# A change to a kernel

A Trainium2 kernel in raw Bass. Each change is traced through the code before it is run; then its result is given, and at the end why.

## The inputs

From the reference program:

~~~python
kernel_name = 'mk_cond_resid_d4_seqx_r8_e43b29'
~~~

The reference program's inputs, by name, type and shape:

~~~text
x: float32 [64, 32, 512]
itok_B_0_15: int32 [64]
itok_B_0_7: int32 [64]
itok_Bx16_0_63: int32 [64, 16]
itok_B_207_1644: int32 [64]
L0_cond_weights: float32 [16, 32, 32]
L1_cond_W: float32 [512, 512]
L1_cond_Wr: float32 [8, 512]
L1_cond_A: float32 [8, 16, 512]
L1_cond_B: float32 [8, 512, 16]
L2_cond_weights: float32 [16, 32, 32]
L3_cond_Wq: float32 [4096, 512]
L3_cond_Wk: float32 [1024, 512]
L3_cond_Wv: float32 [1024, 512]
L3_cond_Wo: float32 [512, 4096]
L3_cond_q_norm_w: float32 [128]
L3_cond_k_norm_w: float32 [128]
L3_cond_k_cache: float32 [64, 32, 8, 128]
L3_cond_v_cache: float32 [64, 32, 8, 128]
~~~

## The kernel

This version passes the check below. Parts that the changes do not touch are left out, as marked.

~~~python
from contextlib import ExitStack
import concourse.bass as bass
from concourse import mybir
from concourse.alu_op_type import AluOpType as ALU
F32, F16, BF16 = mybir.dt.float32, mybir.dt.float16, mybir.dt.bfloat16
I32, U32 = mybir.dt.int32, mybir.dt.uint32
ACT = mybir.ActivationFunctionType
AX = mybir.AxisListType
SP = mybir.EngineType.SP
RMAX = bass.bass_isa.ReduceOp.max
ds = bass.ds
P = 128
B, S, D = 64, 32, 512
BT = P // S
NT = B // BT
# ... lines 16 to 18 left out
ER = E * R
ROUTE = E + ER
HD, HQ, HK = 128, 32, 8
REP = HQ // HK
PAGES, PS, NPP = 64, 32, 16
L = PS * NPP
LK = L + S
LC = L // P
# ... lines 27 to 32 stand in the diff
HALF = HD // 2
HALVES = ROT * HB
PG = HK * 2 * PS
EPS = 1e-6
SCALE = float(HD) ** -0.5
# ... lines 38 to 48 left out
WC = 1024
# ... lines 50 to 52 left out
def after(eng, sem, value):
    if not isinstance(value, int) or value > 0:
        eng.wait_ge(sem, value)
# ... lines 56 to 60 left out
    step(v.tensor_scalar(out=pow2[:, cols].bitcast(I32), in0=mag[:, cols].bitcast(I32), scalar1=EXPONENT,
                         scalar2=None, op0=ALU.bitwise_and))
    step(v.reciprocal(up[:, cols], pow2[:, cols]))
    step(v.tensor_scalar(out=up[:, cols], in0=up[:, cols], scalar1=TOP, scalar2=None, op0=ALU.mult))
    step(v.tensor_scalar(out=down[:, cols], in0=pow2[:, cols], scalar1=1.0 / TOP, scalar2=None, op0=ALU.mult))
# ... lines 66 to 72 stand in the diff
    if n == 1:
        return v.tensor_scalar(out=c[:, 0:1], in0=c[:, 0:1], scalar1=TINY, scalar2=None, op0=ALU.max)
    if n == 2:
        return v.tensor_scalar(out=c[:, 1:2].bitcast(I32), in0=c[:, 0:1].bitcast(I32), scalar1=EXPONENT,
# ... lines 77 to 88 left out
NO = 4
def store_buffers(ot1):
    lent = ot1[:, :, :, :].rearrange("p a h c -> p (a h c)")
    return ([lent[:, i * 2 * D:(i + 1) * 2 * D].bitcast(F16) for i in range(NO)],
            lent[:, NO * 2 * D:NO * 2 * D + 3 * NKV].rearrange("p (a m) -> p a m", a=3))
def store_new_keys(sp, t, j, src, kn_d, stored):
    w = PG // KB
    dst = kn_d[ds(t * BT, BT), :, j * w:(j + 1) * w].rearrange("b p c -> p b c")
    sp.dma_start(dst, src.rearrange("p (b c) -> p b c", b=BT)).then_inc(stored, 16)
def store_new_values(sp, t, vp, vn_d, stored):
    for r, part in enumerate((0, 1, 2, 0)):
        sp.dma_start(vn_d[r, ds(t * P, P), :], vp[:, part, :]).then_inc(stored, 16)
def load_row_scales(sp, b, row_scale, rs_d, loaded):
    for h in range(HB):
        sp.dma_start(row_scale[h * S:(h + 1) * S, :], rs_d[ds(b * S, S), h * HK:(h + 1) * HK]).then_inc(loaded, 16)
# ... lines 104 to 111 stand in the diff
        page_row[0:1, ds(b * NPP + half * (NPP // 2), NPP // 2)], engines=(SP,), min_val=0,
        max_val=PAGES - 1, skip_runtime_bounds_check_because="page numbers are below PAGES")[1]
# ... lines 114 to 122 stand in the diff
            load_page(sp, half * (NPP // 2) + j, page, keys, k_d, loaded)
def load_fresh(sp, b, fresh, vn_d, loaded):
    for r in range(BT):
        sp.dma_start(fresh[r * S:(r + 1) * S, :, :].rearrange("p h c -> p (h c)"),
                     vn_d[r, ds(b * S, S), :]).then_inc(loaded, 16)
def conditional_residual(nc, x, per_row, lens, pages, mixers, lin_t, route_t, b_t, w_t, wo_t, q_norm, k_norm,
                         k_t, v_rows, inv_freq, out):
    x_v = x.rearrange("(t b) s d -> t (b s) d", b=BT)
    out_v = out.rearrange("(t b) s d -> t (b s) d", b=BT)
    x3_d = nc.dram_tensor("x3_scratch", (NT, P, D), F32).ap()
    k_d = nc.dram_tensor("k_parts", (PAGES, P, PG), F16).ap()
    v_d = nc.dram_tensor("v_parts", (PAGES * PS, HK * 2 * HD), F16).ap()
# ... lines 135 to 141 stand in the diff
    with whole:
        def keep(name, shape, dt):
            return whole.enter_context(nc.sbuf_tensor(name, shape, dt))
        ident = keep("ident", [P, P], F32)
        ident16 = keep("ident16", [P, P], F16)
# ... lines 147 to 152 left out
        oscale = keep("oscale", [P, 1], F32)
        v_idx = keep("v_idx", [P, B * LC], I32)
        lens_f = keep("lens_f", [P, B], F32)
        iota = keep("iota", [P, L], F16)
        w = keep("w", [P, WN, KD, 2, WC], F16)
        ROOM = (NPP + 1) * HK * 2 * PS + HK * 2 * P + EV * HK * 2 * HD + HK * HD + 4 * NPP
        room = keep("room", [P, ROOM], F16)
        rscale = [keep(f"rscale{i}", [P, HK], F32) for i in range(2)]
# ... lines 161 to 190 left out
        values1 += [take([HK, 2, HD], F16) for _ in range(LC - EV)]
        values0 += [take([HK, 2, HD], F16) for _ in range(LC - EV)]
        wo_here = columns[:, half:2 * half].rearrange("p (h two d) -> p h two d", two=2, d=D)
        samples = ((keys0, keys1), (query0, query1), (values0, values1), (fresh0, fresh1), rscale, page0)
        ot1 = keep("ot1", [P, 2, HQ, P], BF16)
        inv = [keep(f"inv{i}", [P, HALVES], F32) for i in range(2)]
        out_q = [whole.enter_context(nc.semaphore(f"stored_heads{i}")) for i in range(4)]
        v_out, rs_out = (whole.enter_context(nc.semaphore(s)) for s in ("stored_values", "stored_scales"))
        stores = (out_q, v_out, rs_out)
        early, early_values = (whole.enter_context(nc.semaphore(s)) for s in ("early_samples", "early_values"))
        ab = ExitStack()
        with ab:
            def mid(name, shape, dt):
                return ab.enter_context(nc.sbuf_tensor(name, shape, dt))
# ... lines 205 to 212 left out
            xcol = [mid(f"xcol{i}", [P, 12], F32) for i in range(2)]
            xh = mid("xh", [P, D], F16)
            xl = mid("xl", [P, D], F16)
            xt0 = mid("xt0", [P, KD, 2, P], F16)
# ... lines 217 to 224 stand in the diff
    with ctx:
        def sb(name, shape, dt):
            return ctx.enter_context(nc.sbuf_tensor("mix_" + name, shape, dt))
        def sem(name):
            return ctx.enter_context(nc.semaphore("mix_" + name))
        NSRC = 8
# ... lines 231 to 234 left out
        blocks = sb("blocks", [P, BT, S], F32)
# ... lines 236 to 239 left out
        low = sb("low", [ER, D], F32)
        lent = ot1[:, :, :, :].rearrange("p a h c -> p (a h c)").bitcast(F32)
# ... lines 242 to 263 left out
        turns = ring[1][:, 0:NT * HALF].rearrange("p (t c) -> p t c", t=NT)
# ... lines 265 to 280 left out
        ps = [ctx.enter_context(nc.psum_tensor(f"mix_ps{j}", [P, D], F32)) for j in range(TI)]
# ... lines 282 to 293 left out
        margin, shares, routed, gated, h_turned, hg_t, experts, two, last_mix, three = (sem(s) for s in (
# ... lines 295 to 313 left out
        PARTS = ((0, 0, 0), (0, 0, 2), (3, 4, 3), (3, 4, 1))
# ... lines 315 to 318 left out
        def _(sp):
            def load_scan(q):
                src = sources[q // NSRC][q % NSRC]
                sp.dma_start(ring[q % 2][:, :].rearrange("p (n m) -> p n m", m=src.shape[2]), src
                             ).then_inc(ring_in[q % 2], 16)
            def store(g):
                for j in range(TI):
                    sp.wait_ge(three, g * TI + j + 1)
                    sp.dma_start(x3_d[g * TI + j], xc[j][:, :]).then_inc(stored, 16)
# ... lines 328 to 335 left out
            sp.dma_start(lens_i[:, :], lens.rearrange("(o b) -> o b", o=1).to_broadcast([P, B])).then_inc(inputs, 16)
# ... lines 337 to 341 left out
            sp.dma_start(low[:, :], b_t).then_inc(kept, 16)
# ... lines 343 to 350 left out
            for g in range(NG):
# ... lines 352 to 370 left out
                if g == 2:
                    sp.wait_ge(stored, TI * 16)
                    for i in range(2):
                        sp.dma_start(x3[i][:, :], x3_d[i]).then_inc(x3_in, 16)
# ... lines 375 to 420 left out
        def _(pool):
# ... lines 422 to 432 left out
            nc.gpsimd.tensor_copy(ident16[:, :], ident[:, :]).then_inc(made, 1)
# ... lines 434 to 489 left out
        def _(pe):
# ... lines 491 to 497 left out
            def turn_local(n, bank, cols):
                pe.wait_ge(local, n + 1)
                nc.tensor.transpose(bank[0:2, 0:P], pow2[:, cols], ident[:, :]).then_inc(rows, 1)
            def turn_input():
# ... lines 502 to 504 left out
                for k in range(KD):
                    for h, part in enumerate((xh, xl)):
                        at = (2 * k + h) * P
                        last = nc.tensor.transpose(both_parts[:, at:at + P], part[:, k * P:(k + 1) * P], ident16[:, :])
                last.then_inc(x_turned, 1)
# ... lines 510 to 514 left out
            for g in range(NG):
                t = g * TI
                for j in range(TI):
                    pe.wait_ge(one, t + j + 1)
                    for k in range(KD):
                        last = nc.tensor.transpose(ps[j][:, k * P:(k + 1) * P], xb[j][:, k * P:(k + 1) * P],
                                                   ident[:, :])
                    last.then_inc(turned, 1)
                if g == 0:
                    pe.wait_ge(kept, 3 * 16)
                for j in range(TI):
                    pe.wait_ge(one_t, t + j + 1)
                    for k in range(KD):
                        last = mm(ps[j][:, 0:ROUTE], x1t[j][:, k * P:(k + 1) * P], route[:, k, :], start=(k == 0),
                                  stop=(k == KD - 1))
                    last.then_inc(routed, 1)
# ... lines 531 to 534 left out
                for j in range(TI):
                    pe.wait_ge(gated, t + j + 1)
                    nc.tensor.transpose(ps[j][:, 0:P], hg[j][:, :], ident[:, :]).then_inc(h_turned, 1)
                for j in range(TI):
                    pe.wait_ge(hg_t, t + j + 1)
                    mm(base[j][:, :], hgt[j][:, :], low[:, :], start=False, stop=True).then_inc(experts, 1)
# ... lines 541 to 544 left out
                for j in range(TI):
# ... lines 546 to 548 left out
                    pe.wait_ge(two, t + j + 1)
# ... lines 550 to 553 left out
        def _(dve):
# ... lines 555 to 631 left out
            for t in range(NT):
                last = v.tensor_scalar(out=bias[:, t, :], in0=iota8[:, :], scalar1=small[:, 2, t:t + 1],
                                       scalar2=LANG_BIAS, op0=ALU.is_equal, op1=ALU.mult)
            step(last)
            for g in range(NG):
# ... lines 637 to 715 left out
                for j in range(TI):
                    dve.wait_ge(experts, t + j + 1)
                    after(dve, stored, TI * 16 * g)
                    v.tensor_tensor(xc[j][:, :], base[j][:, :], xb[j][:, :], ALU.add).then_inc(two, 1)
# ... lines 720 to 724 left out
            dve.wait_ge(x_turned, 1)
            step(v.tensor_copy(xt[:, :, :, :].rearrange("p k h c -> p (k h c)"), ps[0][:, :].bitcast(F16)))
            x3_of(NG - 1, range(2))
            spread_to(1, ps[1], slice(0, 2))
# ... lines 729 to 735 stand in the diff
            return ctx.enter_context(nc.sbuf_tensor("proj_" + name, shape, dt))
        def sem(name):
            return ctx.enter_context(nc.semaphore("proj_" + name))
        NB, NR = 4, 4
        LATE = 3
        xt = [xt0, sb("xt1", [P, KD, 2, P], F16)]
        square = [sb(f"square{i}", [P, HB, HD], BF16) for i in range(2)]
# ... lines 743 to 747 left out
        rn = [sb(f"rn{i}", [P, D], F32) for i in range(NR)]
        kr, v32 = xc[0:KB], xc[KB:KB + VB]
        lent = ot1[:, :, :, :].rearrange("p a h c -> p (a h c)")
        turned, vp = store_buffers(ot1)
        blk = [ctx.enter_context(nc.psum_tensor(f"proj_blk{i}", [P, D], F32)) for i in range(NB)]
        tq = [ctx.enter_context(nc.psum_tensor(f"proj_tq{i}", [P, D], F32)) for i in range(2)]
# ... lines 754 to 758 left out
        tab_done, sum_done, kn_done, tq_done, high, low = (sem(s) for s in (
            "tables", "rotated", "keys_normalised", "heads_turned", "heads_high", "heads_low"))
        out_q, v_out, rs_out = stores
# ... lines 762 to 766 left out
        keys, query, values, fresh, rscale, page0 = samples
# ... lines 768 to 782 left out
        scale_chain, wo_row, wo_most, iota_int, iota_done = (sem(s) for s in (
            "scale_chain", "wo_row", "wo_most", "iota_int", "iota"))
        pages_in = sem("pages_in")
        craw = [sb(f"chunk{i}", [P, SC], F32) for i in range(3)]
        cparts = [sb(f"chunk_parts{i}", [P, 2 * SC], F16) for i in range(2)] + [
            lent[:, NO * 2 * D + 3 * NKV:NO * 2 * D + 3 * NKV + 2 * SC].bitcast(F16)]
        c_in = [sem(f"chunk_in{i}") for i in range(3)]
        c_out = [sem(f"chunk_stored{i}") for i in range(3)]
        c_high, c_low = sem("chunk_high"), sem("chunk_low")
        def store_of(t, n):
            count, at = divmod(t * ROT + n, NO)
# ... lines 794 to 799 stand in the diff
                return src, dst[:, :, 0], dst[:, :, 1]
            src = tq[n % 2][:, :].rearrange("p (h b s) -> p b h s", h=HB, b=BT)
            dst = buf[:, :].rearrange("p (b h two s) -> p b h two s", b=BT, two=2, h=HB)
            return src, dst[:, :, :, 0], dst[:, :, :, 1]
# ... lines 804 to 810 left out
        key_c = (k_t.rearrange("(c n) p m -> c p n m", n=2 * halves),
                 k_d.rearrange("(c n) p m -> c p n m", n=2 * halves))
        value_c = (v_rows.rearrange("(c p) (n m) -> c p n m", p=P, m=SC),
                   v_d.rearrange("(c p) (n m) -> c p n m", p=P, m=2 * SC))
        out_c = (wo_t.rearrange("(c n p) m -> c p n m", p=P, n=2),
                 wo_d.rearrange("p (c n) h m -> c p n (h m)", n=2))
        CHUNKS_ALL = NT * CHUNKS
        PARTS = CHUNKS_ALL // 3
# ... lines 819 to 826 left out
        def chunk(i, m):
            kind, at = divmod(m, PARTS)
            n = halves if kind == 0 else 1
            at, half = divmod(at, 2)
            return (key_c, value_c, out_c)[kind][i][ds(at, 1), :, half * n:(half + 1) * n].rearrange(
# ... lines 832 to 839 left out
        def heads_at(t, step):
            if step < 0:
                return None if is_tile(t, 0) else heads_at(t - 1, step + BLK)
            at = step - LATE
# ... lines 844 to 849 stand in the diff
            return None if is_tile(t, 0) else (t - 1, n + BLK - NB)
        @block.sync
        def _(sp):
            def store_heads(t, n):
                idx = t * ROT + n
                sp.wait_ge(high, idx + 1)
# ... lines 856 to 862 stand in the diff
                    store_new_keys(sp, t, n - QB, src, kn_d, out_q[at])
            def store_values(t):
                sp.wait_ge(vmid, (t + 1) * VB)
                sp.wait_ge(vlow, (t + 1) * VB)
                store_new_values(sp, t, vp, vn_d, v_out)
            def store_scales(t, p):
                sp.wait_ge(inv_done, t + 1)
                sp.dma_start(rs_d[ds(t * P, P), :], inv[p][:, 0:HQ]).then_inc(rs_out, 16)
            def load_chunk(m):
                src = chunk(0, m)
                sp.dma_start(craw[m % 3][:, :].rearrange("p (n m) -> p n m", n=src.shape[1]), src
                             ).then_inc(c_in[m % 3], 16)
            def store_chunk(m):
                dst = chunk(1, m)
                sp.wait_ge(c_low, m + 1)
                sp.dma_start(dst, cparts[m % 3][:, :].rearrange("p (n m) -> p n m", n=dst.shape[1])
# ... lines 879 to 896 left out
            sp.dma_start(page0, pages[0:2, :].rearrange("(o b) j -> o (b j)", o=1)).then_inc(pages_in, 16)
            def first_sample():
                for i in range(NO):
                    sp.wait_ge(out_q[i], 16 * -(-ROT // NO))
                sp.wait_ge(v_out, 16 * 4)
                sp.wait_ge(rs_out, 16)
                sp.wait_ge(pages_in, 16)
                sp.wait_ge(wo_scaled, 1)
                sp.wait_ge(iota_done, 2)
# ... lines 906 to 912 stand in the diff
                    early_pages[:] = pages_of(nc, 0, half, page0)
                if half < 2:
                    for j in (at, at + 1):
                        load_page(sp, half * (NPP // 2) + j, early_pages[j], keys[0], k_d, early)
                if n == 8:
                    load_fresh(sp, 0, fresh[0], vn_d, early)
                if n in (9, 10):
                    load_row_scales(sp, n - 9, rscale[n - 9], rs_d, early)
            early_pages = []
            def second_sample(n):
                if n == 2:
                    sp.wait_ge(early, SAMPLE + 16 * HB)
                sp.wait_ge(blk_done, (NT - 1) * BLK + n // 2 * 2)
                half, at = divmod((n - 2) * 2, NPP // 2)
                if at == 0 and half < 2:
                    early_pages[:] = pages_of(nc, 1, half, page0)
                if half < 2:
# ... lines 930 to 936 stand in the diff
                    load_fresh(sp, 1, fresh[1], vn_d, early)
            def body(t, p):
                for n in range(BLK):
                    if chunk_at(t, n) is not None:
# ... lines 941 to 945 left out
                    if heads_at(t, n - 2):
                        store_heads(*heads_at(t, n - 2))
                    if n == 7 and not is_tile(t, 0):
                        store_values(t - 1)
                    if n == 4 and not is_tile(t, NT - 2) and not is_tile(t, NT - 1):
# ... lines 951 to 954 left out
                        sp.dma_start(x3[p][:, :], x3_d[ds(t + 2, 1)].rearrange("o p d -> (o p) d")
# ... lines 956 to 971 left out
            store_heads(NT - 1, QB - 1)
# ... lines 973 to 975 left out
        def _(pe):
            mm = nc.tensor.matmul
            def turn_heads(t, n):
                idx = t * ROT + n
                if n < QB:
                    pe.wait_ge(sum_done, idx + 1)
                    src = rn[n % NR]
# ... lines 983 to 990 stand in the diff
                last.then_inc(tq_done, 1)
            def bank_free(t, n):
                if n < ROT:
                    pe.wait_ge(rot_done, t * ROT + n + 1)
                else:
                    pe.wait_ge(v_read, t * VB + n - ROT + 1)
            def body(t, p):
                after(pe, xturned, 2 * 16 * t)
                for n in range(BLK):
# ... lines 1000 to 1004 left out
                    chunk, at = divmod(n * D, WC)
                    for k in range(KD):
                        wh, wl = (w[:, chunk, k, h, at:at + D] for h in range(2))
                        mm(out, xt[p][:, k, 0, :], wh, start=(k == 0), stop=False)
# ... lines 1009 to 1015 stand in the diff
                    nc.tensor.transpose(wo_ps[0:1, 0:P], pow2[:, 2:3], ident[:, :]).then_inc(wo_row, 1)
                if t == WO_TILES + 1:
                    pe.wait_ge(iota_done, 2)
                    pe.wait_ge(wo_most, 1)
                    mm(wo_ps[:, P:P + 1], ones[0:1], most_wo[0:1], start=True, stop=True).then_inc(wo_reduced, 1)
            tiles(pe, body)
            for n in range(QB, ROT):
                turn_heads(NT - 1, n)
        @block.scalar
        def _(act):
            copy = lambda out, in_, **kw: nc.scalar.activation(out, in_, ACT.Copy, **kw)
            def x_high(t, p):
                act.wait_ge(scaled, t)
                after(act, xturned, 2 * 16 * (t - 1))
# ... lines 1030 to 1036 stand in the diff
                copy(dst, src).then_inc(high, 1)
            def squares(t, n):
                after(act, sq_done, t * ROT + n - 1)
                for h in range(HB):
                    at = h * QB + n if n < QB else HQ + (n - QB) * HB + h
                    last = nc.scalar.activation(square[n % 2][:, h, :], blk[n % NB][:, h * HD:(h + 1) * HD], ACT.Square,
                                                accum_out=ss[:, 0, at:at + 1])
                last.then_inc(sq_done, 1)
            def normalise_keys(t, p, j):
                act.wait_ge(sum_done, t * ROT + QB + j + 1)
                act.wait_ge(inv_done, t + 1)
                for h in range(HB):
                    cols = slice(h * HD, (h + 1) * HD)
                    at = HQ + j * HB + h
                    last = copy(kr[j][:, cols], kr[j][:, cols], scale=inv[p][:, at:at + 1])
                last.then_inc(kn_done, 1)
# ... lines 1053 to 1069 left out
            def body(t, p):
                for n in range(BLK):
# ... lines 1072 to 1096 left out
                    if n >= ROT:
                        j = n - ROT
# ... lines 1099 to 1107 left out
            heads_high(NT - 1, QB)
            middle(NT - 1, 1)
            heads_high(NT - 1, QB + 1)
        @block.gpsimd
        def _(pool):
            g = nc.gpsimd
            def tables(t, p):
                after(pool, rot_done, (t - 1) * ROT)
                for i in range(2):
                    for tab, trig, w in ((ta, cos, wa), (tb, sin, wb)):
                        last = g.tensor_tensor(tab[p][:, i, :].rearrange("p (h c) -> p h c", h=2),
                                               trig[:, ds(t, 1), :].to_broadcast([P, 2, HALF]),
                                               w[:, i, :].rearrange("p (h c) -> p h c", h=2), ALU.mult)
                last.then_inc(tab_done, 1)
            def add(t, n):
# ... lines 1123 to 1137 stand in the diff
                g.tensor_tensor(v32[j][:, :], v32[j][:, :], vp[:, 0, j * D:(j + 1) * D], ALU.subtract
                                ).then_inc(rest1, 1)
            def rest_low(t, j):
                pool.wait_ge(vmid, t * VB + j + 1)
                g.tensor_tensor(vp[:, 2, j * D:(j + 1) * D], v32[j][:, :], vp[:, 1, j * D:(j + 1) * D],
                                ALU.subtract).then_inc(vlow, 1)
            def first_values():
                for i in range(3):
                    pool.wait_ge(c_out[i], 16 * SPLIT)
                for c in range(EV):
                    g.indirect_dma_start(out=values[0][c][:, :, :].rearrange("p h two d -> p (h two d)"), out_offset=None,
                                         in_=v_d, in_offset=bass.IndirectOffsetOnAxis(v_idx[:, c:c + 1].bitcast(U32), 0)
                                         ).then_inc(early_values, 16)
            def later_values(c):
                if c == LC:
                    pool.wait_ge(early_values, 16 * EV)
# ... lines 1154 to 1156 left out
                g.indirect_dma_start(out=values[c // LC][c % LC][:, :, :].rearrange("p h two d -> p (h two d)"),
                                     out_offset=None, in_=v_d,
                                     in_offset=bass.IndirectOffsetOnAxis(v_idx[:, c:c + 1].bitcast(U32), 0)
                                     ).then_inc(early_values, 16)
            def body(t, p):
                for n in range(ROT):
# ... lines 1163 to 1182 left out
            g.iota(iota_i, pattern=[[1, L]], base=0, channel_multiplier=0).then_inc(iota_int, 1)
            pool.wait_ge(iota_int, 1)
            g.tensor_copy(iota[:, :], iota_i).then_inc(iota_done, 1)
# ... lines 1186 to 1191 left out
        def _(dve):
# ... lines 1193 to 1204 left out
            def mean(t, p):
                dve.wait_ge(sq_done, (t + 1) * ROT)
# ... lines 1207 to 1228 left out
            def rotate(t, p, n):
                idx = t * ROT + n
                if n == 0:
                    dve.wait_ge(tab_done, t + 1)
                dve.wait_ge(sq_done, idx + 1)
                after(dve, sum_done, idx - 1)
                src = blk[n % NB][:, :].rearrange("p (h c) -> p h c", h=HB)
                cos_w = ta[p][:, n // QB, :].unsqueeze(1).to_broadcast([P, HB, HD])
                v.tensor_tensor(ra[n % 2][:, :].rearrange("p (h c) -> p h c", h=HB), src, cos_w, ALU.mult)
                src = blk[n % NB][:, :].rearrange("p (h two c) -> p h two c", h=HB, two=2)[:, :, ::-1, :]
# ... lines 1239 to 1242 left out
            def heads_low(t, n):
                dve.wait_ge(high, t * ROT + n + 1)
                src, hi, lo = head_views(t, n)
                v.tensor_tensor(lo, src, hi, ALU.subtract).then_inc(low, 1)
# ... lines 1247 to 1261 left out
            def body(t, p):
# ... lines 1263 to 1286 left out
                if t == WO_TILES + 1:
# ... lines 1288 to 1290 left out
                    v.tensor_tensor(oscale[:, :], down[:, 1:2], down[:, 2:3], ALU.mult).then_inc(wo_scaled, 1)
# ... lines 1292 to 1307 left out
            dve.wait_ge(vlow, (NT - 1) * VB)
            j, bank, scale = VB - 1, blk[(BLK - 1) % NB], col[(NT - 1) % 2][:, 6:7]
            for to in (v32[j][:, :], vp[:, 0, j * D:(j + 1) * D]):
                last = v.tensor_scalar(out=to, in0=bank[:, :], scalar1=scale, scalar2=None, op0=ALU.mult)
# ... lines 1312 to 1318 stand in the diff
    START = 1
    ctx = ExitStack()
    with ctx:
        def sb(name, shape, dt):
            return ctx.enter_context(nc.sbuf_tensor("att_" + name, shape, dt))
        def sem(name):
            return ctx.enter_context(nc.semaphore("att_" + name))
        keys, query, values, fresh, rscale, page0 = samples
        norm = [sb(f"norm{i}", [P, LK], F32) for i in range(2)]
        WOH = 4
        HERE = wo_here.shape[1]
        wo_rest = sb("wo", [P, HQ - HERE, 2, D], F16)
        page_row = sb("page_row", [1, B * NPP], I32)
        idx = [sb(f"idx{i}", [P, LC], U32) for i in range(2)]
        mask = [sb(f"mask{i}", [P, S + L + S], F32) for i in range(2)]
        prob = [sb(f"prob{i}", [P, LK], F32) for i in range(2)]
        col = [sb(f"col{i}", [P, 4], F32) for i in range(2)]
        parts = [sb(f"parts{i}", [P, BT, S], F16) for i in range(2)]
        tph = [sb(f"tph{i}", [P, L + P], F16) for i in range(2)]
        tpl = [sb(f"tpl{i}", [P, L], F16) for i in range(2)]
        ot = [sb("ot0", [P, 2, HQ, P], BF16), ot1]
# ... lines 1340 to 1343 left out
        tr = [ctx.enter_context(nc.psum_tensor(f"att_tr{i}", [P, D], F32)) for i in range(2)]
        tr_new = ctx.enter_context(nc.psum_tensor("att_tr_new", [P, P], F16))
        o_ps = ctx.enter_context(nc.psum_tensor("att_o", [P, D], F32))
        y_ps = ctx.enter_context(nc.psum_tensor("att_y", [P, D], F32))
        wo_in, unmasked = [sem(f"wo_in{i}") for i in range(2)], sem("unmasked")
        kq_in = [sem(f"keys_in{i}") for i in range(2)]
# ... lines 1350 to 1354 left out
        idx_done, idx_seen, qk_seen = sem("idx"), sem("idx_seen"), sem("scores_seen")
# ... lines 1356 to 1369 left out
        def quad_views(quad, k, p):
            bi, half = divmod(k, HK // QUAD)
            heads = slice(half * QUAD * REP, (half + 1) * QUAD * REP)
            src = quad[:, :].rearrange("p (h s) -> p h s", s=S)
            return src, [ot[p][:, a, heads, bi * S:(bi + 1) * S] for a in range(2)]
        WO_BEHIND = {0: (0, 1, 2, 3, 4, 5), 4: (6,), 5: (7,)}
        def wo_of(first, last):
            return wo_here[:, first:last] if last <= HERE else wo_rest[:, first - HERE:last - HERE]
        out_q, v_out, rs_out = stores
# ... lines 1379 to 1384 left out
        def cached(q):
            return (slice(0, L), slice(L, LK)) if q == 0 else (slice(S, LK), slice(0, S))
        def row_scale(i):
            bi, h = divmod(i, HK)
            return rscale[bi % 2][:, h:h + 1]
# ... lines 1390 to 1394 left out
        def _(sp):
            def load(t, bi):
                p = bi % 2
                b = t * BT + bi
                if b == 2:
                    for heads in out_q:
                        sp.wait_ge(heads, 16 * (NT * ROT // len(out_q)))
                    sp.wait_ge(v_out, 16 * NT * 4)
# ... lines 1403 to 1409 stand in the diff
                if c >= 2:
                    sp.wait_ge(wo_in[c % 2], 16 * (c // 2))
                heads = (c * WOH, (c + 1) * WOH)
                sp.dma_start(wo_of(*heads), wo_d[:, heads[0]:heads[1], :, :]).then_inc(wo_in[c % 2], 16)
            def result(t, p):
                sp.wait_ge(res_done, t + 1)
                sp.dma_start(out_v[ds(t, 1)].rearrange("o p d -> (o p) d"), res[p][:, :]).then_inc(stored[p], 16)
            def body(t, p, past):
                for bi in range(BT):
                    if past or bi > 1:
                        load(t, bi)
                    for c in WO_BEHIND.get(t * BT + bi, ()):
                        load_wo(c)
                    if bi == 1 and past == 2:
                        result(t - 2, p)
                after(sp, stored[p], 8 * t - 8 * p)
                sp.dma_start(res[p][:, :], x3_d[ds(t, 1)].rearrange("o p d -> (o p) d")).then_inc(x_in[p], 16)
            turned, vp = store_buffers(ot1)
            for j in range(KB):
                at = ((NT - 1) * ROT + QB + j) % NO
                store_new_keys(sp, NT - 1, j, turned[at], kn_d, out_q[at])
            store_new_values(sp, NT - 1, vp, vn_d, v_out)
            sp.dma_start(page_row[:, :], pages.rearrange("(o b) j -> o (b j)", o=1)).then_inc(pages_in, 16)
# ... lines 1433 to 1439 left out
        def _(pool):
            g = nc.gpsimd
            def gather(b, p, c):
                if c == 0:
                    after(pool, pv_done, (b - 1) * HK)
                    g.tensor_copy(idx[p][:, :], v_idx[:, ds(b * LC, LC)]).then_inc(idx_done, 1)
# ... lines 1446 to 1458 left out
            def out_low(t, k, p):
                pool.wait_ge(o_kept, t * (U // QUAD) + k + 1)
                src, dst = quad_views(of, k, p)
                g.tensor_tensor(dst[1], src, dst[0], ALU.subtract).then_inc(ol_done, 1)
            def body(t, p, past):
                for i in range(U):
# ... lines 1465 to 1468 left out
                    bi, c = i // HK + 1, i % HK - (HK - LC)
                    if c >= 0 and (bi < BT or t < NT - 1) and t * BT + bi > 1:
                        gather(t * BT + bi, bi % 2, c)
# ... lines 1472 to 1478 left out
        def _(pe):
            mm = nc.tensor.matmul
            def scores(t, i):
                bi, h = divmod(i, HK)
                p, q = bi % 2, i % 2
                n = t * U + i
# ... lines 1485 to 1491 stand in the diff
                nh, nl = keys[p][:, NPP, h, 0, :], keys[p][:, NPP, h, 1, :]
                old, new = (sc[q][:, part] for part in cached(q))
                old = old.rearrange("p (n s) -> p n s", s=PS)
                for a, k, kn, start, stop in ((qh, kh, nh, True, False), (qh, kl, nl, False, False),
                                              (ql, kh, nh, False, True)):
                    mm(old, a, k, start=start, stop=stop)
                    last = mm(new, a, kn, start=start, stop=stop)
                last.then_inc(qk_done, 1)
            def turn(n, q):
# ... lines 1501 to 1503 left out
                for c in range(LC):
                    last = nc.tensor.transpose(tr[q][:, c * P:(c + 1) * P], old[:, c * P:(c + 1) * P], ident[:, :])
                last.then_inc(tr_done, 1)
            def turn_new(n, q):
                pe.wait_ge(new_done, n + 1)
                after(pe, tn_done, n)
                nc.tensor.transpose(tr_new[:, :], parts[q][:, :, :].rearrange("p a s -> p (a s)"), ident16[:, :]
                                    ).then_inc(trn_done, 1)
            def weigh(t, i):
                bi, h = divmod(i, HK)
                p, q = bi % 2, i % 2
                n = t * U + i
                if isinstance(n, int) and n == 0:
                    pe.wait_ge(early_values, 16 * 2 * LC)
# ... lines 1518 to 1532 left out
            def project(t, p, h):
# ... lines 1534 to 1539 left out
                for a, w, start, stop in ((0, 0, True, False), (0, 1, False, False), (1, 0, False, True)):
                    last = mm(y_ps[:, :], ot[p][:, a, h, :], wo_of(h, h + 1)[:, 0, w, :], start=(h == 0 and start),
                              stop=(h == HQ - 1 and stop))
                if h == HQ - 1:
                    last.then_inc(y_done, 1)
# ... lines 1545 to 1565 left out
        def _(act):
            copy = lambda out, in_, **kw: nc.scalar.activation(out, in_, ACT.Copy, **kw)
            def exps(n, i, q):
                act.wait_ge(nb_done, n + 1)
                nc.scalar.activation(prob[q][:, :], prob[q][:, :], ACT.Exp, bias=col[q][:, 1:2],
                                     scale=row_scale(i), accum_out=col[q][:, 2:3]).then_inc(exp_done, 1)
            def high(n, q):
# ... lines 1573 to 1579 left out
            def keep_out(t, k, p):
# ... lines 1581 to 1584 left out
                src, dst = quad_views(o_ps, k, p)
# ... lines 1586 to 1604 left out
        def _(dve):
# ... lines 1606 to 1612 left out
            def maximum(t, i):
                bi, h = divmod(i, HK)
                q = i % 2
                n = t * U + i
                if h == 0:
# ... lines 1618 to 1621 left out
                    dve.wait_ge(mask_done, t * BT + bi + 1)
                after(dve, norm_done, n - 1)
                hold(dve, qk_done, n + 1, qk_seen)
                at = S if q == 0 else 0
# ... lines 1626 to 1641 left out
            def low(n, q):
# ... lines 1643 to 1711 left out
~~~

## The check

Each version is built for the chip and then run in the instruction-level simulator with its race detector on. The run must end, and the outputs must be finite and agree with the reference within bounds. A version can fail by a data race, a semaphore race, a deadlock, NaN or inf, wrong values, a read of memory that it has not written, or a refusal by the build. The simulator fills memory that was never written with NaN and refuses most reads of bytes that still belong to an earlier tile.

## Change 1, to the kernel above

~~~diff
--- before.py
+++ after.py
@@ -27,6 +27,8 @@
 NQ, NKV = HQ * HD, HK * HD
 NW = NQ + 2 * NKV
 QB, KB, VB = NQ // D, NKV // D, NKV // D
+RB = 2
+TB = QB - RB
 ROT = QB + KB
 BLK = ROT + VB
 HB = D // HD
@@ -66,7 +68,7 @@
 def raw_part(w, k, c):
     return w[:, c, k].rearrange("p h m -> p (h m)").bitcast(F32)
 X_SCALED, X_STEPS = 5, 8
-SAMPLE = 16 * (NPP + 2 + HB + BT)
+SAMPLE = 16 * (NPP + 3 + HB + BT)
 def input_scale(v, c, x, vw, up, n):
     if n == 0:
         return v.tensor_reduce(c[:, 0:1], x[:, :], AX.X, ALU.max, apply_absolute_value=True)
@@ -104,8 +106,11 @@
 def load_new_keys(sp, b, keys, kn_d, loaded):
     sp.dma_start(keys[:, NPP].rearrange("p h two s -> p (h two s)"),
                  kn_d[ds(b, 1)].rearrange("o p m -> (o p) m")).then_inc(loaded, 16)
-def load_query(sp, t, bi, query, q_d, loaded):
-    sp.dma_start(query[:, :, :, :].rearrange("p h two c -> p h (two c)"),
+def load_query(sp, t, bi, query, q_d, qr_d, loaded):
+    b = t * BT + bi
+    sp.dma_start(query[:, TB:QB].rearrange("p g two (h s) -> p (g two h) s", s=S), qr_d[ds(b * S, S), :],
+                 transpose=True).then_inc(loaded, 16)
+    sp.dma_start(query[:, 0:TB].rearrange("p h two c -> p h (two c)"),
                  q_d[ds(t, 1), :, :, bi, :].rearrange("o g p c -> p (o g) c")).then_inc(loaded, 16)
 def pages_of(nc, b, half, page_row):
     return nc.values_load_multi_w_load_instructions(
@@ -114,9 +119,9 @@
 def load_page(sp, n, page, keys, k_d, loaded):
     sp.dma_start(keys[:, n].rearrange("p h two s -> p (h two s)"),
                  k_d[ds(page, 1)].rearrange("o p m -> (o p) m")).then_inc(loaded, 16)
-def load_sample(nc, sp, b, t, bi, keys, query, row_scale, page_row, k_d, kn_d, q_d, rs_d, loaded):
+def load_sample(nc, sp, b, t, bi, keys, query, row_scale, page_row, k_d, kn_d, q_d, qr_d, rs_d, loaded):
     load_new_keys(sp, b, keys, kn_d, loaded)
-    load_query(sp, t, bi, query, q_d, loaded)
+    load_query(sp, t, bi, query, q_d, qr_d, loaded)
     load_row_scales(sp, b, row_scale, rs_d, loaded)
     for half in range(2):
         for j, page in enumerate(pages_of(nc, b, half, page_row)):
@@ -135,7 +140,8 @@
     wo_d = nc.dram_tensor("wo_parts", (P, HQ, 2, D), F16).ap()
     kn_d = nc.dram_tensor("k_new_parts", (B, P, PG), F16).ap()
     vn_d = nc.dram_tensor("v_new_parts", (BT, B * S, NKV), BF16).ap()
-    q_d = nc.dram_tensor("q_parts", (NT, QB, P, BT, 2 * HB * S), F16).ap()
+    q_d = nc.dram_tensor("q_parts", (NT, TB, P, BT, 2 * HB * S), F16).ap()
+    qr_d = nc.dram_tensor("q_row_parts", (B * S, RB * 2 * D), F16).ap()
     max_d = nc.dram_tensor("weights_most", (P, 2), F32).ap()
     rs_d = nc.dram_tensor("q_row_scales", (B * S, HQ), F32).ap()
     whole = ExitStack()
@@ -217,8 +223,8 @@
             mixing(nc, ident, ident16, mag, pow2, up, down, cs, vw, v_idx, lens_f, iota, max_d, ot1, cos, sin, wa, wb, w, split_sems, x3, xc, stored, xcol, xh, xl, xt0, per_row,
                    lens, mixers, lin_t, route_t, b_t, w_t, q_norm, k_norm, inv_freq, k_t, v_rows, x_v, x3_d, taker())
             projections(nc, ident, ident16, mag, pow2, up, down, oscale, iota, cs, vw, cos, sin, wa, wb, w, split_sems, x3, xc, stored, xcol, xh, xl, xt0, samples, ot1, inv, stores, early, early_values, taker, v_idx, pages, wo_t, k_t,
-                        v_rows, x3_d, q_d, rs_d, kn_d, vn_d, k_d, v_d, wo_d)
-        attention(nc, ident, ident16, oscale, iota, v_idx, lens_f, samples, ot1, stores, early, early_values, wo_here, k_d, v_d, kn_d, vn_d, q_d, rs_d, wo_d, x3_d, out_v, pages)
+                        v_rows, x3_d, q_d, qr_d, rs_d, kn_d, vn_d, k_d, v_d, wo_d)
+        attention(nc, ident, ident16, oscale, iota, v_idx, lens_f, samples, ot1, stores, early, early_values, wo_here, k_d, v_d, kn_d, vn_d, q_d, qr_d, rs_d, wo_d, x3_d, out_v, pages)
 def mixing(nc, ident, ident16, mag, pow2, up, down, cs, vw, v_idx, lens_f, iota, max_d, ot1, cos, sin, wa, wb, w, split_sems, x3, xc, stored, xcol, xh, xl, xt, per_row, lens,
            mixers, lin_t, route_t, b_t, w_t, q_norm, k_norm, inv_freq, k_t, v_rows, x_v, x3_d, take):
     ctx = ExitStack()
@@ -729,7 +735,7 @@
             scales_of(v, step, mag, pow2, up, down, slice(0, 2))
             x3_of(NG - 1, range(2, TI))
 def projections(nc, ident, ident16, mag, pow2, up, down, oscale, iota, cs, vw, cos, sin, wa, wb, w, split_sems, x3, xc, x3_stored, col, xh, xl, xt0, samples, ot1, inv, stores, early, early_values, taker, v_idx, pages, wo_t, k_t, v_rows,
-                x3_d, q_d, rs_d, kn_d, vn_d, k_d, v_d, wo_d):
+                x3_d, q_d, qr_d, rs_d, kn_d, vn_d, k_d, v_d, wo_d):
     ctx = ExitStack()
     with ctx:
         def sb(name, shape, dt):
@@ -794,6 +800,8 @@
             return at, count
         def head_views(t, n):
             buf = turned[store_of(t, n)[0]]
+            if TB <= n < QB:
+                return rn[n % NR][:, :], buf[:, 0:D], buf[:, D:2 * D]
             if n < QB:
                 src = tq[n % 2][:, :].rearrange("p (h b s) -> p b h s", h=HB, b=BT)
                 dst = buf[:, :].rearrange("p (b two h s) -> p b two h s", b=BT, two=2, h=HB)
@@ -844,6 +852,8 @@
             if at < 0:
                 return None if is_tile(t, 0) or at + ROT < QB else (t - 1, ROT + at)
             return (t, at) if at < QB else None
+        def turns(t, n):
+            return t * (ROT - RB) + (n + 1 if n < TB else n + 1 - RB)
         def unread(t, n):
             if n >= NB:
                 return t, n - NB
@@ -856,7 +866,10 @@
                 sp.wait_ge(low, idx + 1)
                 at, _ = store_of(t, n)
                 src = turned[at][:, :]
-                if n < QB:
+                if TB <= n < QB:
+                    dst = qr_d[ds(t * P, P), (n - TB) * 2 * D:(n - TB + 1) * 2 * D]
+                    sp.dma_start(dst, src).then_inc(out_q[at], 16)
+                elif n < QB:
                     dst = q_d[ds(t, 1), n].rearrange("o p b c -> (o p) b c")
                     sp.dma_start(dst, src.rearrange("p (b c) -> p b c", b=BT)).then_inc(out_q[at], 16)
                 else:
@@ -906,7 +919,7 @@
                 for i in range(3):
                     sp.wait_ge(c_out[i], 16 * SPLIT)
                 load_new_keys(sp, 0, keys[0], kn_d, early)
-                load_query(sp, 0, 0, query[0], q_d, early)
+                load_query(sp, 0, 0, query[0], q_d, qr_d, early)
             def first_rest(n):
                 half, at = divmod(n * 2, NPP // 2)
                 if at == 0 and half < 2:
@@ -930,7 +943,7 @@
                     for j in (at, at + 1):
                         load_page(sp, half * (NPP // 2) + j, early_pages[j], keys[1], k_d, early)
                 if n == 5:
-                    load_query(sp, 0, 1, query[1], q_d, early)
+                    load_query(sp, 0, 1, query[1], q_d, qr_d, early)
                 if n == 6:
                     load_new_keys(sp, 1, keys[1], kn_d, early)
                 if n == BLK - 2:
@@ -983,8 +996,9 @@
                 else:
                     pe.wait_ge(kn_done, t * KB + n - QB + 1)
                     src = kr[n - QB]
-                after(pe, high, idx - 1)
-                after(pe, low, idx - 1)
+                held = idx - 1 if n < TB else idx - 1 - RB
+                after(pe, high, held)
+                after(pe, low, held)
                 for h in range(HB):
                     last = nc.tensor.transpose(tq[n % 2][:, h * P:(h + 1) * P], src[:, h * P:(h + 1) * P],
                                                ident[:, :])
@@ -1009,7 +1023,7 @@
                         mm(out, xt[p][:, k, 0, :], wl, start=False, stop=False)
                         last = mm(out, xt[p][:, k, 1, :], wh, start=False, stop=(k == KD - 1))
                     last.then_inc(blk_done, 1)
-                    if heads_at(t, n):
+                    if heads_at(t, n) and not TB <= heads_at(t, n)[1] < QB:
                         turn_heads(*heads_at(t, n))
                 if t == WO_TILES:
                     pe.wait_ge(wo_local, 1)
@@ -1030,7 +1044,10 @@
                 copy(xh[:, :], x3[p][:, :], scale=col[p][:, 2:3]).then_inc(xhigh, 1)
             def heads_high(t, n):
                 idx = t * ROT + n
-                act.wait_ge(tq_done, idx + 1)
+                if TB <= n < QB:
+                    act.wait_ge(sum_done, idx + 1)
+                else:
+                    act.wait_ge(tq_done, turns(t, n))
                 at, stored = store_of(t, n)
                 after(act, out_q[at], stored * 16)
                 src, dst, _ = head_views(t, n)
@@ -1123,15 +1140,12 @@
                 pool.wait_ge(rot_done, t * ROT + n + 1)
                 if t == 0 and n == QB:
                     pool.wait_ge(x3_stored, 16 * NT)
-                if n >= QB:
-                    after(pool, tq_done, (t - 1) * ROT + n + 1)
-                    out = kr[n - QB]
-                elif n >= NR:
-                    pool.wait_ge(tq_done, t * ROT + n - NR + 1)
-                    out = rn[n % NR]
-                else:
-                    after(pool, tq_done, (t - 1) * ROT + n + QB - NR + 1)
-                    out = rn[n % NR]
+                out = kr[n - QB] if n >= QB else rn[n % NR]
+                last_t, last = (t, n - NR) if NR <= n < QB else (t - 1, n if n >= QB else n + QB - NR)
+                if TB <= last < QB:
+                    after(pool, low, last_t * ROT + last + 1)
+                elif last_t >= 0:
+                    pool.wait_ge(tq_done, turns(last_t, last))
                 g.tensor_tensor(out[:, :], ra[n % 2][:, :], rb[n % 2][:, :], ALU.add).then_inc(sum_done, 1)
             def rest(t, j):
                 pool.wait_ge(v_read, t * VB + j + 1)
@@ -1312,7 +1326,7 @@
             last.then_inc(v_read, 1)
             for j in range(KB):
                 heads_low(NT - 1, QB + j)
-def attention(nc, ident, ident16, oscale, iota, v_idx, lens_f, samples, ot1, stores, early, early_values, wo_here, k_d, v_d, kn_d, vn_d, q_d, rs_d, wo_d, x3_d,
+def attention(nc, ident, ident16, oscale, iota, v_idx, lens_f, samples, ot1, stores, early, early_values, wo_here, k_d, v_d, kn_d, vn_d, q_d, qr_d, rs_d, wo_d, x3_d,
               out_v, pages):
     U = BT * HK
     QUAD = 4
@@ -1403,7 +1417,7 @@
                     sp.wait_ge(rs_out, 16 * NT)
                 after(sp, qk_done, (b - 1) * HK)
                 after(sp, exp_done, (b - 1) * HK)
-                load_sample(nc, sp, b, t, bi, keys[p], query[p], rscale[p], page_row, k_d, kn_d, q_d, rs_d, kq_in[p])
+                load_sample(nc, sp, b, t, bi, keys[p], query[p], rscale[p], page_row, k_d, kn_d, q_d, qr_d, rs_d, kq_in[p])
                 after(sp, pv_done, (b - 1) * HK)
                 load_fresh(sp, b, fresh[p], vn_d, vn_in[p])
             def load_wo(c):
@@ -1485,7 +1499,7 @@
                 if h == 0:
                     if (t, bi) == (0, 1):
                         pe.wait_ge(early, 2 * SAMPLE)
-                    after(pe, kq_in[p], (NPP + 2 + HB) * 16 * (t * (BT // 2) + bi // 2))
+                    after(pe, kq_in[p], (NPP + 3 + HB) * 16 * (t * (BT // 2) + bi // 2))
                 after(pe, max_done, n)
                 qh, ql = query[p][:, h, 0, :], query[p][:, h, 1, :]
                 kh, kl = keys[p][:, 0:NPP, h, 0, :], keys[p][:, 0:NPP, h, 1, :]
~~~

### Trace

1. Hunks in diff order.
 - Constants: `RB = 2`, `TB = QB - RB`. With QB = 4096/512 = 8, TB is 6, so blocks 6 and 7 take a new path.
 - `SAMPLE`: `NPP + 2` becomes `NPP + 3`.
 - `load_query`: a transposing DMA fills `query[:, 6:8]` from `qr_d`, and a plain DMA fills `query[:, 0:6]` from `q_d`.
 - `load_sample` and the signatures pass `qr_d`.
 - DRAM: `q_d` shrinks to TB groups, `qr_d` is (2048, 2048) F16.
 - `head_views`: blocks 6 and 7 use `rn` (SBUF) as source and two halves of `buf` as destinations.
 - `turns(t, n)`: a new count for `tq_done`.
 - `store_heads`: blocks 6 and 7 go to `qr_d` on `out_q[at]`.
 - `first_sample` and `second_sample` pass `qr_d`.
 - PE `turn_heads`: threshold `held`; the body skips 6 and 7.
 - ACT `heads_high`: `sum_done` or `turns`.
 - Pool `add`: new reuse waits for `rn` and `kr`.
 - Attention: `load_sample` call and the `kq_in` count.

2. Store layout. For n = 6, hi is `buf[:, 0:D]` and lo is `buf[:, D:2 * D]`. `turned[i]` is 2*D 16-bit columns bitcast to F16, so it holds 1024 columns. The destination columns are 0:1024 for n = 6 and 1024:2048 for n = 7. A row of `qr_d` is therefore (g, two, h, d) with d of 128, and rows t*128 + b*32 + s. Both sides are [128, 1024]. The extents agree.

3. Load layout. The source `qr_d[ds(b * S, S), :]` is [32, 2048] with b = t*BT + bi, which is rows t*128 + bi*32 on. Its column is (g two h)*128 + d. The destination is [128, 16, 32], indexed d, (g two h), s. Splitting 2048 transposed columns into 16 groups of 128 partitions gives `query[d, 6+g, two, h*32+s]`. The old path wrote `"p (b two h s)"`, whose per-sample part is two, h, s. The same order reaches `qh, ql`, provided that the 3-D destination takes the 128-column groups in sequence.

4. Is the transposing DMA legal? It is issued from SP, F16, into SBUF, with 32 source rows and no cast or accumulate. The Trainium skill's DMA page asks for HWDGE, 2-byte dtype, an SBUF destination, a partition dim that is a multiple of 16 and 32-byte alignment. The offset of group 6 inside the query is 6*256*2 = 3072 bytes, a multiple of 32. The base of `query` comes from left-out lines. How the builder treats a 3-D destination is not settled by the printed lines. That page also warns that two transposing streams corrupt each other; all printed transposing DMAs are on SP, one stream, so that hazard does not arise.

5. Plain part of the query. The load reads [128, 6, 256] from `q_d[ds(t,1), :, :, bi, :]` and writes `query[:, 0:TB]`, [128, 6, 256]. Stores to `q_d` take n in 0..5 only, since 6 and 7 are caught first. No index passes 5. The two loads cover groups 0..5 and 6..7, disjoint and complete.

6. Load counts. Per sample: 16 pages + 1 new-key load + 2 query loads + 4 scale loads = 23, and `NPP + 3 + HB` = 23. With four fresh loads SAMPLE is 27*16. In `second_sample` the wait is SAMPLE + 16*HB, because `first_rest` also loads the second sample's row scales. By then the issued total is 27 + 4 DMAs, which is equal. The final 2*SAMPLE matches two samples. The counts close.

7. Order from `qr_d` stores to reads. Tile 0 blocks 6 and 7 have indices 6 and 7, slots 2 and 3, second use, count 32. `first_sample` waits each `out_q[i]` for 16*3 = 48 before loading. Each slot's next store follows `after(act, out_q[at], stored * 16)`, so increments do not overlap on one semaphore. Later samples wait at b == 2 for 16*40 on every slot, all 160 stores. Each read is after full completion counts.

8. Order of blocks on PE. `heads_at` gives at = step - 3: steps 3..10 yield blocks 0..7, and steps 1 and 2 of the next tile yield 8 and 9. With 6 and 7 skipped, PE raises `tq_done` eight times per tile. `turns`: n = 0 gives 8t+1, n = 5 gives 8t+6, n = 8 gives 8t+7, n = 9 gives 8t+8. For t = 15 the last is 128, produced by the trailing `range(QB, ROT)`. The numbering is exact.

9. PSUM bank `tq[n % 2]` reuse.
 - n = 8 in tile t: the last user of `tq[0]` is block 4. `held` = idx - 3 = 10t+5, met once block 4 is done by ACT and DVE.
 - n = 9: held = 10t+6, block 5 done, the last user of `tq[1]`.
 - n = 0 of tile t+1: held = 10(t+1) - 1, so block 8 is done. n = 1 gives block 9; n = 2 gives block 0.
 Blocks 6 and 7 touch no `tq`, and every rewrite follows both readers.

10. Does ACT read `rn` before it is written? `heads_high` for 6 waits `sum_done` ≥ idx+1, raised by Pool's add that writes `rn[6 % 4]` = `rn[2]`; Pool raises it in n order. For block 8 it waits `tq_done` ≥ 8t+7, after its own transpose. DVE's `heads_low` waits `high` ≥ idx+1, which orders it behind Pool through ACT. Its operands `rn` and hi are both SBUF starting at partition 0, so the differing-quadrant hazard on the skill's Vector page does not apply.

11. Is `rn` overwritten too soon? Pool n = 4..7 reuse blocks 0..3 of the same tile and wait `turns(t, n-4)`; only PE read those. n = 0 and 1 reuse blocks 4 and 5 of tile t-1, again by `turns`. n = 2 and 3 reuse blocks 6 and 7 and wait `low` ≥ 10(t-1)+7 and +8. That value follows DVE's read, and DVE's op waited on `high`, which follows ACT's read. For n = 8 and 9, `kr` waits 8(t-1)+7 and +8, PE's last read. Both readers are covered in each case.

12. First tile. With t = 0 and n = 2, last_t = -1 and the value is -3, so `after` skips; the `elif` is false for the others. Could t be a runtime value that makes `last_t >= 0` unclear? `store_of` does `divmod(t * ROT + n, NO)` and its result indexes the Python list `turned`, so t acts as a plain integer here.

13. Deadlock. Pool's add(t, 2) needs `heads_low(t-1, 6)`, which needs `heads_high(t-1, 6)`, which needs add(t-1, 6), an earlier Pool instruction. SP stores block 6 at step 11 of tile t-1, when n - 2 = 9, and that store waits on `low`. The exact DVE and ACT slots are left out, but ACT's new wait is one that the old transpose also needed, so it is weaker than before. The next rotate that feeds add(t, 2) belongs to a later tile. No cycle shows.

14. Left-out lines might still hold a `tq_done` total of ten per tile, or a `kq_in` count of 22 DMAs. None is printed, so nothing follows from that.

15. Slot reuse by the new store. ACT writes `buf[:, 0:D]` only after the slot's previous store; DVE writes the other half after `high`; SP waits both `high` and `low`. Values are the same fp32 data split into F16 parts, without the intermediate fp32 transpose, so accuracy holds.

16. Weighing. The riskiest new access is Pool's rewrite of `rn[2]` and `rn[3]`, closed by `after(pool, low, last_t * ROT + last + 1)`. The remaining doubt is the builder's acceptance and group order of the 3-D transposing DMA. Nothing printed fails, so the forecast is a pass.

Verdict before the run: it passes the check (chance of passing: 75 in 100).

### Result

The version passed the check.

## Why change 1 passed

A near version deadlocked:

~~~text
DeadlockException: Deadlock detected!
simulate(): machine quiescent with 7 timeline(s) still parked — deadlock:
  Core 0: ACT waits for SP, SP waits for ACT.
  Core 0: ACT is stuck at I-6353 (Activation, kernel.py:1039): stored_heads2 (Sem102) is 16 and must be >= 32. SP I-1542 (DMACopy, kernel.py:873) would add 16, but comes 1 instruction after I-1541, where SP is stuck; 30 more instructions would add to it.
  Core 0: SP is stuck at I-1541 (EventSemaphore, just before kernel.py:873): proj_heads_high (Sem194) is 10 and must be >= 11. ACT I-6353 (Activation, kernel.py:1039) would add 1, but ACT is stuck at it; 149 more instructions would add to it.
[cut]
~~~

From that version to this one:

~~~diff
--- before.py
+++ after.py
@@ -869,4 +869,5 @@
                 if TB <= n < QB:
                     dst = qr_d[ds(t * P, P), (n - TB) * 2 * D:(n - TB + 1) * 2 * D]
+                    sp.dma_start(dst, src).then_inc(out_q[at], 16)
                 elif n < QB:
                     dst = q_d[ds(t, 1), n].rearrange("o p b c -> (o p) b c")
~~~

The place where the near version breaks is the store branch for blocks 6 and 7. `store_of(t, n)` counts every block: index `t * ROT + n` uses slot index mod 4, and before reuse ACT waits `after(act, out_q[at], stored * 16)`. So every block, on the new path too, must raise its slot's semaphore. In the passing version `sp.dma_start(dst, src).then_inc(out_q[at], 16)` does so, and also fills `qr_d`.

The near version computes `dst` but lacks that line. Slot 2 holds index 2, then 6, then 10 (tile 1, block 0). For index 10 `stored` is 2, so ACT needs 32. Index 2 gave 16 and index 6 gave nothing, which is the message's "stored_heads2 (Sem102) is 16 and must be >= 32". SP I-1541 waits for proj_heads_high at 11, which is `sp.wait_ge(high, idx + 1)` for index 10, and the next instruction to raise it is ACT I-6353, itself stuck. The next increment, SP I-1542, comes after that wait, so the cycle closes.

The rule comes from the code: the reuse count includes every block, so every block's store must increment. With the line present, index 6 lifts the slot to 32 before index 10, and the run passed.

The trace in hindsight. The forecast was right. Step 7 decided it: slots 2 and 3, second use, count 32, and all 160 stores counted; it never quoted the store that raises `out_q` for blocks 6 and 7.

Step 12 is false where it says "the `elif` is false for the others". At t = 0, n = 3 takes the `if` branch with value -2, and n = 4 to 7 have `last_t` = 0, so they wait for `tq_done` at 1 to 4.

Step 13 rested on left-out ACT and DVE lines. The pass settles steps 3, 4 and 16 for builder and simulator: the three-dimensional transposing load is accepted and its group order gives right values. Chip behaviour was not run.

To carry over. When a change gives some blocks a separate store branch, check that the branch still raises the slot's semaphore, because a reuse wait computed from the running block index counts those blocks too.
